# A change to a kernel

A Trainium2 kernel in raw Bass. Each change is traced through the code before it is run; then its result is given, and at the end why.

## The inputs

From the reference program:

~~~python
kernel_name = 'mk_prb_d2_jaxref_r4_c7d531'
~~~

The reference program's inputs, by name, type and shape:

~~~text
L0_attn_hidden_states: float32 [4, 1024, 256]
L0_attn_alpha: float32 [1, 1, 256]
L0_attn_fc_w: float32 [256, 256]
L0_attn_fc_b: float32 [256]
L0_attn_fc_r_w: float32 [256, 256]
L0_attn_fc_r_b: float32 [256]
L0_attn_fc_i_w: float32 [256, 256]
L0_attn_fc_i_b: float32 [256]
L0_attn_fc_gate_w: float32 [256, 256]
L0_attn_fc_gate_b: float32 [256]
L0_attn_norm_w: float32 [256]
L0_attn_norm2_w: float32 [256]
L0_attn_mlp_gate_w: float32 [768, 256]
L0_attn_mlp_gate_b: float32 [768]
L0_attn_mlp_fc_w: float32 [768, 256]
L0_attn_mlp_fc_b: float32 [768]
L0_attn_out_w: float32 [256, 768]
L0_attn_out_b: float32 [256]
L0_ffn_fast_b: float32 [16, 16]
L0_ffn_w_fc: float32 [1024, 256]
L0_ffn_w_proj: float32 [256, 1024]
L0_ffn_u: float32 [1024, 16]
L0_ffn_v: float32 [16, 256]
L0_ffn_gate: float32 []
L1_attn_norm_w: float32 [256]
L1_attn_skip_w: float32 [512, 256]
L1_attn_in_w: float32 [512, 256]
L1_attn_conv_w: float32 [512, 4]
L1_attn_conv_b: float32 [512]
L1_attn_wd1: float32 [64, 512]
L1_attn_wd2: float32 [512, 64]
L1_attn_wd2_b: float32 [512]
L1_attn_wB: float32 [16, 512]
L1_attn_wC: float32 [16, 512]
L1_attn_A_log: float32 [512, 16]
L1_attn_W_D: float32 [512]
L1_attn_out_w: float32 [256, 512]
L1_ffn_gate_w: float32 [256, 8]
L1_ffn_gate_b: float32 [8]
L1_ffn_w1: float32 [8, 256, 2048]
L1_ffn_b1: float32 [8, 2048]
L1_ffn_w2: float32 [8, 1024, 256]
L1_ffn_b2: float32 [8, 256]
~~~

## The kernel

This version passes the check below. Parts that the changes do not touch are left out, as marked.

~~~python
from contextlib import ExitStack
import concourse.bass as bass
from concourse import mybir
P = 128
F32 = mybir.dt.float32
F32R = mybir.dt.float32r
BF16 = mybir.dt.bfloat16
I32 = mybir.dt.int32
U32 = mybir.dt.uint32
ALU = mybir.AluOpType
ACT = mybir.ActivationFunctionType
AX_X = mybir.AxisListType.X
NTOK = 4096
SEQ = 1024
D = 256
KD = D // P
T = 512
NCH = NTOK // T
CPS = SEQ // T
SUB = T // P
MLP = 768
KM = MLP // P
HID = 1024
KH = HID // P
# ... lines 25 to 39 left out
    pool.affine_select(out=tile[:, :], in_=tile[:, :], compare_op=ALU.not_equal, fill=1.0, base=0,
                       pattern=[[-1, P]], channel_multiplier=1).then_inc(done, 1)
NE = 8
TOPK = 2
FF = 1024
KF = FF // P
NJ = NTOK // P
NPICK = TOPK * NJ
S = 256
# ... lines 49 to 52 left out
FMS = 4
def layer0(nc, dram):
    order = ([f"F{m}" for m in range(FMS)] + ["MS"] + [f"F{m}" for m in range(FMS, KH)]
             + [g for m in range(KM) for g in (f"MG{m}", f"MF{m}")] + ["O0", "O1"]
             + ["XT0", "XT1", "HT0", "HT1", "R0", "R1", "I0", "I1", "H0", "H1", "GA0", "GA1"]
             + ["N0", "N1", "Q0", "Q1", "L"])
# ... lines 59 to 61 left out
    with ExitStack() as ctx:
        def sb(name, shape, dt=F32):
            return ctx.enter_context(nc.sbuf_tensor(name, shape, dt))
        def sem(name):
            return ctx.enter_context(nc.semaphore(name))
        bank = [ctx.enter_context(nc.psum_tensor(f"bank{i}", [P, T], F32)) for i in range(BANKS)]
# ... lines 68 to 73 left out
        brow = sb("brow", [P, D])
# ... lines 75 to 82 left out
        ident = sb("ident", [P, P])
# ... lines 84 to 87 left out
        sp = sb("sp", [P, 3, KD])
# ... lines 89 to 101 left out
        seen = sb("seen", [P, SUB])
# ... lines 103 to 127 left out
        carry = sb("carry", [P, KD])
        keep = sb("keep", [P, 1])
# ... lines 130 to 151 left out
        s_scan = sem("s_scan")
        s_carry = sem("s_carry")
# ... lines 154 to 163 left out
        def wait_filled(eng, g, c):
            b, i = place[g]
            eng.wait_ge(filled[b], c * uses + (uses + i + 1))
# ... lines 167 to 254 left out
        def _(act):
# ... lines 256 to 284 left out
            def decay(c):
                for k in range(KD):
                    wait_drained(act, f"R{k}", c)
                    if k == 0:
                        act.wait_ge(s_scan, (c + 1) * KD + KD)
                    act.activation(aT[:, k], rT[:, k], ACT.Exp, scale=ca[:, k:k + 1]).then_inc(s_a, 1)
            project(-1)
            decay(-1)
            with act.Fori(0, NCH) as c:
# ... lines 294 to 301 left out
                for m in range(KM):
# ... lines 303 to 306 left out
                    inc_drained(act.activation(mg[:, m % 2], ps(g)[:], ACT.Gelu,
                                               bias=vec[:, V0["mg_b"] + m:V0["mg_b"] + m + 1]), g)
# ... lines 309 to 315 left out
        def _(dve):
# ... lines 317 to 364 left out
            for a in range(2):
                half = slice(a * T, (a + 1) * T)
# ... lines 367 to 370 left out
            for k in range(KD):
                for a in range(2):
                    half = slice(a * T, (a + 1) * T)
# ... lines 374 to 396 left out
            def squares(c):
                for k in range(KD):
                    dve.wait_ge(s_a, c * KD + (KD + k + 1))
                    dve.tensor_tensor(qT[:, k], aT[:, k], aT[:, k], ALU.mult).then_inc(s_a2, 1)
                for k in range(KD):
                    wait_drained(dve, f"XT{k}", c)
                    dve.tensor_tensor(hs2[:, k], f32(xnTh[:, k]), f32(xnTl[:, k]), ALU.add).then_inc(s_xsum, 1)
            dve.sem_inc(s_scan, KD)
            dve.sem_inc(s_rinv, 1)
            dve.sem_inc(s_carry, 3)
# ... lines 407 to 413 left out
            with dve.Fori(0, NCH) as c:
                for k in range(KD):
                    dve.wait_ge(s_q, c * KD + (k + 1))
                    wait_drained(dve, f"H{k}", c - 1)
                    dve.tensor_tensor(tT[:, k], tT[:, k], qT[:, k], ALU.mult).then_inc(s_s, 1)
                for k in range(KD):
                    dve.wait_ge(s_s, c * KD + (k + 1))
                    dve.wait_ge(s_carry, c * 3 + 3)
                    dve.tensor_tensor_scan(oT[:, k], aT[:, k], tT[:, k], carry[:, k:k + 1],
                                           ALU.mult, ALU.add).then_inc(s_scan, 1)
                for k in range(KD):
                    dve.wait_ge(s_scan, c * KD + (KD + k + 1))
                    dve.tensor_scalar(carry[:, k:k + 1], oT[:, k, T - 1:T], keep[:, 0:1], None, ALU.mult).then_inc(s_carry, 1)
                dve.wait_ge(s_carry, c * 3 + 5)
                dve.tensor_scalar(keep[:], keep[:], -1.0, 1.0, ALU.mult, ALU.add).then_inc(s_carry, 1)
                for k in range(KD):
                    wait_drained(dve, f"GA{k}", c - 1)
                    dve.tensor_tensor(oT[:, k], oT[:, k], gT[:, k], ALU.mult).then_inc(s_og, 1)
                for k in range(KD):
                    dve.wait_ge(s_og, c * KD + (k + 1))
                    dve.wait_ge(s_xsum, c * KD + (k + 1))
                    dve.tensor_tensor(hs2[:, k], oT[:, k], hs2[:, k], ALU.add).then_inc(s_hs2, 1)
                for k in range(KD):
                    dve.wait_ge(s_hs2, c * KD + (k + 1))
                    dve.tensor_tensor(sq[:, k], hs2[:, k], hs2[:, k], ALU.mult).then_inc(s_sq, 1)
# ... lines 439 to 441 left out
                for k in range(KD):
                    dve.tensor_tensor(h2h[:, k], hs2[:, k], rinv[:], ALU.mult).then_inc(s_h2h, 1)
                for k in range(KD):
                    dve.tensor_tensor(sq[:, k], hs2[:, k], rinv[:], ALU.mult).then_inc(s_h2, 1)
                    dve.wait_ge(s_h2, c * KD + (k + 1))
                    dve.tensor_tensor(h2l[:, k], sq[:, k], f32(h2h[:, k]), ALU.subtract).then_inc(s_h2l, 1)
# ... lines 448 to 461 left out
                for j in range(2):
                    wait_filled(dve, f"O{j}", c)
                    inc_drained(dve.tensor_tensor(x1[:, 2 * j:2 * j + 2], ps(f"O{j}")[:].rearrange("p (s d) -> p s d", s=2),
                                                  xres[:, 2 * j:2 * j + 2], ALU.add), f"O{j}")
                turned_h(c)
                wait_drained(dve, "O0", c)
                wait_drained(dve, "O1", c)
# ... lines 469 to 477 left out
                for s in range(SUB):
                    dve.tensor_tensor(x1p[:, s], x1[:, s], xn1[:, s], ALU.add).then_inc(s_l1, 1)
# ... lines 480 to 488 left out
        def _(pe):
# ... lines 490 to 496 left out
            for a in range(2):
                for k in range(KD):
                    last = mm(bank[1 + a][:], inv_d[:], wabs[:, k, a], start=(k == 0), stop=(k == KD - 1))
            last.then_inc(p_prep, 1)
            wabs = abs_j.rearrange("p k (a n) -> p (k a) n", a=2)
            for k in range(KH):
                last = mm(bank[3][:, 0:D], inv_h[:], wabs[:, k], start=(k == 0), stop=(k == KH - 1))
            last.then_inc(p_prep, 1)
            pe.wait_ge(s_prep, LOWZ_STEP)
            for k in range(KD):
                for a in range(2):
                    last = mm(bank[4 + 2 * k + a][:], low_z[:, k * P:(k + 1) * P], low_u[:, a * T:(a + 1) * T],
                              start=True, stop=True)
            last.then_inc(p_prep, 1)
# ... lines 511 to 518 left out
            def product(g, w, cols, rhs, nk, c, ready=None):
# ... lines 520 to 525 left out
                for k in range(nk):
                    if ready is not None:
                        ready(1, k)
                    last = mm(ps(g)[:], w[0][:, k, cols], rhs[1][:, k], start=False, stop=(k == nk - 1))
                inc_filled(last, g)
            def turn(g, src, k, c):
                wait_bank(pe, g, c)
                for s in range(SUB):
                    last = pe.transpose(ps(g)[:, s * P:(s + 1) * P], src[:, s, k * P:(k + 1) * P], ident[:])
                inc_filled(last, g)
            def project(c):
# ... lines 537 to 546 left out
                for j, name in enumerate(("R", "I", "H", "GA")):
                    for m in range(KD):
                        product(f"{name}{m}", (w_ph, w_pl), slice(j * D + m * P, j * D + (m + 1) * P), (hTh, hTl), KD, c,
                                ready=h_ready if j + m == 0 else None)
            project(-1)
            for p in range(after, len(order)):
# ... lines 553 to 556 left out
            with pe.Fori(0, NCH) as c:
# ... lines 558 to 564 left out
                for m in range(KH):
                    if m == FMS:
                        wait_bank(pe, "MS", c)
                        for k in range(KD):
                            pe.wait_ge(s_sq, c * KD + (k + 1))
                            last = mm(ps("MS")[:], inv_d[:], sq[:, k], start=(k == 0), stop=(k == KD - 1))
                        inc_filled(last, "MS")
                    product(f"F{m}", (w_fh, w_fl), slice(m * P, (m + 1) * P), (xnTh, xnTl), KD, c,
                            ready=x_ready if m == 0 else None)
                for m in range(KM):
                    for j, name in enumerate(("MG", "MF")):
                        product(f"{name}{m}", (w_mh, w_ml), slice(j * MLP + m * P, j * MLP + (m + 1) * P), (h2h, h2l), KD, c,
                                ready=h2_ready if m + j == 0 else None)
                pe.wait_ge(s_hs2, c * KD + KD)
                for j in range(2):
                    wait_bank(pe, f"O{j}", c)
                    for s in (2 * j, 2 * j + 1):
                        cols = slice(s * P, (s + 1) * P)
                        out = ps(f"O{j}")[:, (s % 2) * D:(s % 2 + 1) * D]
                        for k in range(KD):
                            mm(out[:, k * P:(k + 1) * P], hs2[:, k, cols], ident[:], start=(s % 2 + k == 0), stop=False,
                               skip_group_check=True)
                        for m in range(KH):
                            if s == 0:
                                pe.wait_ge(s_fsq, c * KH + (m + 1))
                            mm(out, fT[:, m, cols], w_j[:, m], start=False, stop=False, skip_group_check=True)
                        for m in range(KM):
                            if s == 0:
                                wait_drained(pe, f"MF{m}", c)
                            last = mm(out, mT[:, m, cols], w_o[:, m], start=False, stop=(s % 2 == 1 and m == KM - 1),
                                      skip_group_check=True)
                    inc_filled(last, f"O{j}")
# ... lines 597 to 603 left out
                for s in range(SUB):
                    for k in range(KD):
                        if s == 0:
                            wait_drained(pe, f"N{k}", c)
                        last = mm(ps("L")[:, s * 8:(s + 1) * 8], xn1T[:, k, s * P:(s + 1) * P], gw[:, k],
                                  start=(k == 0), stop=(k == KD - 1))
                inc_filled(last, "L")
LOWZ_STEP = 1 + 2 * KD + 3 + 1
PREP_STEPS = LOWZ_STEP + 2 * (2 + 4 * KD) + 2 + 4 * KH + 2 * KD
E_IN = 512
KE = E_IN // P
NST = 16
DR = 64
TAPS = 4
PAD = TAPS - 1
NSEQ = NTOK // SEQ
V1 = {}
_at = 0
for _name, _n in (("norm_w", KD), ("conv_w", KE * TAPS), ("conv_b", KE), ("dt_b", KE), ("A_log", KE * NST),
                  ("W_D", KE)):
    V1[_name] = _at
# ... lines 625 to 657 stand in the diff
        w_x = sb("w_x", [P, KE, DR + 2 * NST])
        w_dt = sb("w_dt", [DR, E_IN])
        w_out = sb("w_out", [P, KE, D])
# ... lines 661 to 671 stand in the diff
        dl = [sb(f"dl{h}", [P, KE, T]) for h in range(2)]
# ... lines 673 to 685 stand in the diff
        w_in, xr_in, mo_out, b_out = sem("w_in"), sem("xr_in"), sem("mo_out"), sem("b_out")
        b_in = [sem(f"b_in{i}") for i in range(2)]
        dst_in = sem("dst_in")
        rows_in, picks_out = [sem(f"rows_in{i}") for i in range(2)], [sem(f"picks_out{i}") for i in range(2)]
        s_id, s_sel, s_pad, s_prep, s_A = sem("s_id"), sem("s_sel"), sem("s_pad"), sem("s_prep"), sem("s_A")
        filled, drained = sem("filled"), sem("drained")
        s_xp, s_pk, s_sum, s_cv, s_silu = sem("s_xp"), sem("s_pk"), sem("s_sum"), sem("s_cv"), sem("s_silu")
        s_row, s_ez, s_ln, s_wm, s_c, s_lw, s_dl, s_ux = (sem("s_row"), sem("s_ez"), sem("s_ln"), sem("s_wm"), sem("s_c"),
# ... lines 694 to 700 stand in the diff
        def wait_drained(eng, g, p):
            eng.wait_ge(drained, turn[g, p] + 1)
        def conv_w(e, k):
            at = V1["conv_w"] + e * TAPS + k
            return vec[:, at:at + 1]
        def column(name, e):
            return vec[:, V1[name] + e:V1[name] + e + 1]
        def region(p, e):
            at = PAD + (p % 2) * T
            return xpad[:, e, at:at + T]
        w_loads = [(w_si[:], dram["w_si"]), (w_x[:, :, 0:DR], dram["w_x"][:, :, 2 * NST:2 * NST + DR]),
                   (w_x[:, :, DR:DR + 2 * NST], dram["w_x"][:, :, 0:2 * NST]), (w_dt[:], dram["w_dt"]),
                   (w_out[:], dram["w_out"]), (vec[:], dram["vec1"])]
        @block.sync
        def _(sp):
            sp.dma_start(xr[:], dram["xrT"][0:P]).then_inc(xr_in, 16)
            sp.dma_start(dst[:], dram["dst"]).then_inc(dst_in, 16)
            for tile, src in w_loads:
                sp.dma_start(tile, src).then_inc(w_in, 16)
            def load_rows(j):
                if j >= NJ:
                    return
                if j >= 2:
                    sp.wait_ge(picks_out[j % 2], 16 * TOPK * (j // 2))
                sp.dma_start(rows[:, j % 2], dram["xn1"][j * P:(j + 1) * P, :]).then_inc(rows_in[j % 2], 16)
            load_rows(0)
            load_rows(1)
            def load_xr(p):
                wait_filled(sp, "SK3", p - 1)
# ... lines 730 to 739 stand in the diff
                src = bT[p:p + 1, j * NG:(j + 1) * NG, :].to_broadcast([P, NG, T])
                sp.dma_start(bb[:, G % 2], src).then_inc(b_in[G % 2], 16)
            def store_rows(p, j):
                wait_drained(sp, f"O{j}", p)
                at = T + p * T + 2 * j * P
# ... lines 745 to 771 stand in the diff
        @block.gpsimd
# ... lines 773 to 781 stand in the diff
                taps = pk[:, e % 2]
                pool.wait_ge(s_pk, (p * KE + e + 1) * TAPS)
# ... lines 784 to 823 stand in the diff
                if k == 0:
                    pool.wait_ge(rows_in[j % 2], 16 * (j // 2 + 1))
                at = k * NJ + j
# ... lines 827 to 841 stand in the diff
        def _(act):
            act.wait_ge(w_in, 16 * len(w_loads))
            act.activation(A[:], vec[:, V1["A_log"]:V1["A_log"] + KE * NST], ACT.Exp).then_inc(s_prep, 1)
            act.wait_ge(s_id, 2)
            for e in range(KE):
                act.activation(diag[:, e], ident[:], ACT.Copy, scale=column("W_D", e)).then_inc(s_diag, 1)
            def take_in(p, e):
                wait_filled(act, f"IN{e}", p)
                act.activation(region(p, e), rb[:], ACT.Copy).then_inc(drained, 1)
            def taps(p, e, half):
                wait_drained(act, f"IN{e}", p)
                if p >= 1:
                    act.wait_ge(s_dl, p)
                if p * KE + e >= 2:
                    act.wait_ge(s_cv, p * KE + e - 1)
                at = (p % 2) * T
                for k in (0, 1) if half == 0 else (2,):
                    act.activation(pk[:, e % 2, k], xpad[:, e, at + k:at + k + T], ACT.Copy, scale=conv_w(e, k)).then_inc(s_pk, 1)
                if half == 1:
                    act.activation(pk[:, e % 2, PAD], region(p, e), ACT.Identity, scale=conv_w(e, PAD),
                                   bias=column("conv_b", e)).then_inc(s_pk, 1)
# ... lines 863 to 869 stand in the diff
                wait_drained(act, "SK3", p)
                act.activation(xs[p % 2][:], cv, ACT.Silu).then_inc(s_silu, 1)
# ... lines 872 to 886 stand in the diff
                wait_filled(act, f"O{j}", p)
# ... lines 888 to 963 stand in the diff
        def _(dve):
            dve.wait_ge(s_prep, 1)
            dve.tensor_scalar(A[:], A[:], -1.0, None, ALU.mult).then_inc(s_A, 1)
# ... lines 967 to 1008 stand in the diff
                    pe.wait_ge(drained, turn[g, p])
                if g[:2] in ("IN", "SK"):
                    e = int(g[2:])
                    if g == "IN0":
                        pe.wait_ge(xr_in, p * 16 + 16)
                    col = (E_IN if g[:2] == "IN" else 0) + e * P
                    for k in range(KD):
                        last = mm(rb[:], w_si[:, k, col:col + P], xr[:, k], start=(k == 0), stop=(k == KD - 1))
                elif g == "BD":
                    pe.wait_ge(s_silu, 2 * p + 1)
                    for e in range(KE):
                        last = mm(rb[0:DR + 2 * NST, :], w_x[:, e], xs[p % 2][:, e], start=(e == 0), stop=(e == KE - 1))
                elif g[:2] == "DT":
                    e = int(g[2:])
                    wait_drained(pe, "BD", p)
# ... lines 1024 to 1072 stand in the diff
    with ExitStack() as ctx:
        def sb(name, shape, dt=F32):
            return ctx.enter_context(nc.sbuf_tensor("r_" + name, shape, dt))
        def sem(name):
            return ctx.enter_context(nc.semaphore("r_" + name))
        ps_before = ctx.enter_context(nc.psum_tensor("r_ps_before", [P, NPICK * NE], F32))
        ps_total = ctx.enter_context(nc.psum_tensor("r_ps_total", [P, NPICK * NE], F32))
        lg = sb("lg", [P, NJ, NE])
        m8 = sb("m8", [P, NJ, 8])
        i8 = sb("i8", [P, NJ, 8], U32)
        pick = sb("pick", [P, TOPK, NJ])
        oh = sb("oh", [P, NPICK, NE])
        wts = sb("wts", [P, TOPK, NJ])
        ex = sb("ex", [P, 3, NJ])
# ... lines 1087 to 1096 left out
        base = sb("base", [P, NE])
        onesrow = ones[:, 0:NPICK]
        before = sb("before", [P, NPICK, NE])
# ... lines 1100 to 1105 left out
        block = ctx.enter_context(nc.Block())
        @block.gpsimd
        def _(pool):
            pool.memset(ones[:], 1.0).then_inc(s_c, 1)
            pool.wait_ge(s_c, 1)
            pool.affine_select(out=upper[:], in_=ones[:], compare_op=ALU.is_gt, fill=0.0, base=0, pattern=[[1, P]],
                               channel_multiplier=-1).then_inc(s_c, 1)
            pool.iota(io_e[:], pattern=[[1, NE]], base=0, channel_multiplier=0,
                      allow_small_or_imprecise_dtypes=True).then_inc(s_c, 1)
            pool.iota(io_m[:], pattern=[[S, TMAX]], base=0, channel_multiplier=0,
                      allow_small_or_imprecise_dtypes=True).then_inc(s_c, 1)
            pool.iota(io_t[:], pattern=[[1, NT]], base=0, channel_multiplier=0,
# ... lines 1118 to 1127 left out
        def _(act):
            act.wait_ge(s_d, 2 * NJ + 1)
            act.activation(ex[:, 1], ex[:, 0], ACT.Exp).then_inc(s_ex, 1)
# ... lines 1131 to 1138 left out
        def _(dve):
# ... lines 1140 to 1145 left out
            def over(row, k):
                return row.rearrange("p (o n) -> p o n", o=1).to_broadcast([row.shape[0], k, row.shape[1]])
# ... lines 1148 to 1185 left out
SPLITS = 2 * KF
D_STEPS = 2 * NJ + 3 + 3 + 1 + NE + 15
PAIRS = KF // 2
SPLITS = 2 * PAIRS
D_STEPS = 2 * NJ + 3 + 3 + 1 + NE + 15
def experts(nc, dram):
    with ExitStack() as ctx:
        def sb(name, shape, dt=F32):
            return ctx.enter_context(nc.sbuf_tensor("e_" + name, shape, dt))
        def sem(name):
            return ctx.enter_context(nc.semaphore("e_" + name))
        NS = S // P
        HR = 4
        TURN_AT, ROWS_AT = 2, 4
        turned = [ctx.enter_context(nc.psum_tensor(f"e_turned{i}", [P, KD, S], F32)) for i in range(2)]
        hbank = [ctx.enter_context(nc.psum_tensor(f"e_h{i}", [P, 2, S], F32)) for i in range(HR)]
        obank = [ctx.enter_context(nc.psum_tensor(f"e_o{i}", [P, NS, D], F32)) for i in range(2)]
        ident = sb("ident", [P, P])
# ... lines 1204 to 1223 left out
        s_turn, s_xT, s_h, s_sg, s_ac, s_o, s_y = (sem("turn"), sem("xT"), sem("h"), sem("sg"), sem("ac"), sem("o"),
                                                   sem("y"))
        block = ctx.enter_context(nc.Block())
        H0, AC0, AL0, AH0, O0, WL0, Y0, X0 = 2 * KF, KF, KF, KF, 2 * KF, 2 * SPLITS, 3, 2
# ... lines 1228 to 1238 left out
        def piece(w, mm):
            return w[:].rearrange("p k (j n) -> p k j n", j=2)[:, :, :, 2 * mm * P:(2 * mm + 2) * P]
# ... lines 1241 to 1244 left out
        def _(sp):
# ... lines 1246 to 1253 left out
            def load_rows(t, i):
                sp.wait_ge(s_turn, t + 1)
                sp.dma_start(xg[i][:], dram["xg"][bass.ds(t * S, S), :].rearrange("(s p) d -> p s d", p=P)).then_inc(x_in[i], 16)
# ... lines 1257 to 1261 left out
            def load_b2(t, i):
                e = sp.value_load(tex[0:1, bass.ds(t, 1)], min_val=0, max_val=NE - 1)
                sp.wait_ge(s_y, t + (Y0 - 1))
                sp.wait_ge(tex_in, 16)
                sp.dma_start(b2[i][:], dram["b2"][bass.ds(e, 1), :].to_broadcast([P, D])).then_inc(b2_in[i], 16)
            def store(t, i):
                sp.wait_ge(s_y, t + (Y0 + 1))
# ... lines 1269 to 1302 left out
        def _(act):
# ... lines 1304 to 1318 left out
            def tile(t, g, i, follows):
                act.wait_ge(b1_in[i], g * 16 + 16)
                for m in range(KF):
                    act.wait_ge(s_h, t * KF + (H0 + m + 1))
                    act.wait_ge(s_ac, t * KF + (AC0 + m - 1))
                    act.activation(sg[:, m % 2], hbank[m % HR][:, 1], ACT.Silu,
                                   bias=b1[i][:, KF + m:KF + m + 1]).then_inc(s_sg, 1)
# ... lines 1326 to 1439 left out
        def sb(name, shape, dt=F32):
            return ctx.enter_context(nc.sbuf_tensor("c_" + name, shape, dt))
        def sem(name):
            return ctx.enter_context(nc.semaphore("c_" + name))
# ... lines 1444 to 1450 left out
        s_add, s_y1, s_y2 = sem("add"), sem("y1"), sem("y2")
# ... lines 1452 to 1546 left out
~~~

## The check

Each version is built for the chip and then run in the instruction-level simulator with its race detector on. The run must end, and the outputs must be finite and agree with the reference within bounds. A version can fail by a data race, a semaphore race, a deadlock, NaN or inf, wrong values, a read of memory that it has not written, or a refusal by the build. The simulator fills memory that was never written with NaN and refuses most reads of bytes that still belong to an earlier tile.

## Change 1, to the kernel above

~~~diff
--- before.py
+++ after.py
@@ -625,33 +625,31 @@
     _at += _n
 NV1 = _at
 def mamba(nc, dram):
-    NB = 3
+    HALF = KE // 2
+    NB = 5
+    NA = 4
     NG = 4
-    STEPS = NCH * NST
+    NU = 2 * NST
+    STEPS = NCH * NU
     C0 = DR + NST
-    TOP, MID = 0, 1
-    ahead = {(n, MID): [g] for n, g in enumerate(("SK0", "SK1", "SK2", "SK3", "O0", "BD", "DT0", "DT1", "DT3", "O1",
-                                                  "IN0"))}
-    ahead |= {(12 + e, MID): [f"IN{e + 1}"] for e in range(KE - 1)}
-    TAKEN = [(11, 1), (13, 0), (14, 0), (15, 0)]
-    ahead[8, TOP] = ["DT2"]
-    def chunk_of(g, q, n):
-        p = q - 1 if g[0] == "O" else q + 2 if n >= 10 else q + 1
+    AHEAD = 3
+    ahead = {0: "SK0", 2: "SK1", 4: "SK2", 6: "SK3", 8: "O0", 10: "BD", 12: "DT0", 14: "DT1", 16: "DT2", 18: "DT3", 20: "O1",
+             22: "IN0", 24: "IN1", 26: "IN2", 28: "IN3"}
+    def chunk_of(g, q):
+        p = q - 1 if g[0] == "O" else q + 2 if g[:2] == "IN" else q + 1
         return p if 0 <= p < NCH else None
-    slots = [(-2, n) for n in range(10, NST)] + [(q, n) for q in range(-1, NCH) for n in range(NST)]
-    order = [(g, chunk_of(g, q, n)) for q, n in slots for at in (TOP, MID) for g in ahead.get((n, at), [])
-             if chunk_of(g, q, n) is not None]
+    slots = [(-2, n) for n in range(22, NU)] + [(q, n) for q in range(-1, NCH) for n in range(NU)]
+    order = [(ahead[n], chunk_of(ahead[n], q)) for q, n in slots if n in ahead and chunk_of(ahead[n], q) is not None]
     order += [("O0", NCH - 1), ("O1", NCH - 1)]
     turn = {key: k for k, key in enumerate(order)}
-    HALF = KE // 2
     bT = nc.dram_tensor("scratch_bT", (NCH, NST, T), F32, kind="Internal").ap()
     with ExitStack() as ctx:
         def sb(name, shape, dt=F32):
             return ctx.enter_context(nc.sbuf_tensor("m_" + name, shape, dt))
         def sem(name):
             return ctx.enter_context(nc.semaphore("m_" + name))
-        y = ctx.enter_context(nc.psum_tensor("m_y", [P, KE, T], F32))
-        da = [ctx.enter_context(nc.psum_tensor(f"m_da{i}", [P, T], F32)) for i in range(2)]
+        y = ctx.enter_context(nc.psum_tensor("m_y", [P, HALF, T], F32))
+        da = [ctx.enter_context(nc.psum_tensor(f"m_da{i}", [P, T], F32)) for i in range(NA)]
         cb = ctx.enter_context(nc.psum_tensor("m_cb", [P, T], F32))
         rb = ctx.enter_context(nc.psum_tensor("m_rb", [P, T], F32))
         w_si = sb("w_si", [P, KD, 2 * E_IN])
@@ -661,11 +659,13 @@
         vec = sb("vec", [P, NV1])
         A = sb("A", [P, KE * NST])
         ident = sb("ident", [P, P])
-        sel = sb("sel", [DR + 2 * NST, NST])
+        sel = sb("sel", [3 * 2 * NST, NST], BF16)
         xr = sb("xr", [P, KD, T])
         xpad = sb("xpad", [P, KE, PAD + 2 * T])
         spare = sb("spare", [P, 4, KE, T])
-        y1, cv, ez, w, lw = spare[:, 0], spare[:, 1], spare[:, 1], spare[:, 2], spare[:, 3]
+        cv, ez, w, lw = spare[:, 1], spare[:, 1], spare[:, 2], spare[:, 3]
+        y1 = [[spare[:, 0, 0:HALF], spare[:, 0, HALF:KE]], [sb("y1", [P, HALF, T])[:]] * 2]
+        bcr = spare[DR:DR + 2 * NST, 1, KE - 1]
         pk = spare[:, 2:4]
         xs = [sb(f"xs{h}", [P, KE, T]) for h in range(2)]
         sk = [sb(f"sk{h}", [P, KE, T]) for h in range(2)]
@@ -673,13 +673,15 @@
         ux = [sb(f"ux{h}", [P, KE, T]) for h in range(2)]
         drb = sb("drb", [DR + 2 * NST, T])
         dr = drb[0:DR]
-        brow = [drb[DR:DR + 2 * NST], sb("brow1", [2 * NST, T])[:]]
+        brow = drb[DR:DR + 2 * NST]
+        bc3 = [sb(f"bc3{h}", [3 * 2 * NST, T], BF16) for h in range(2)]
+        bc2 = spare[DR:DR + 2 * NST, 1, KE - 2].bitcast(BF16)[:, 0:T]
         diag = sb("diag", [P, KE, P])
         bb = sb("bb", [P, 2, NG, T])
-        work = sb("work", [P, NB + 2, KE, T])
-        bx, hc = work[:, 0:NB], work[:, NB:NB + 2]
+        work = sb("work", [P, NB + 4, HALF, T])
+        bx, hc = work[:, 0:NB], work[:, NB:NB + 4]
         rows = sb("rows", [P, 2, D])
-        hh = sb("hh", [P, KE, T])
+        hh = sb("hh", [P, 2, HALF, T])
         mo = sb("mo", [P, 2, D])
         dst = sb("dst", [P, NPICK], I32)
         carry = sb("carry", [P, NST, KE])
@@ -694,7 +696,8 @@
                                                          sem("s_lw"), sem("s_dl"), sem("s_ux"))
         s_exp, s_bx, s_cb, s_scan, s_carry, s_hc, s_y = (sem("s_exp"), sem("s_bx"), sem("s_cb"), sem("s_scan"), sem("s_carry"),
                                                          sem("s_hc"), sem("s_y"))
-        s_y1, s_diag = sem("s_y1"), sem("s_diag")
+        s_y1, s_diag, s_hi, s_res, s_mid, s_low = (sem("s_y1"), sem("s_diag"), sem("s_hi"), sem("s_res"), sem("s_mid"),
+                                                   sem("s_low"))
         block = ctx.enter_context(nc.Block())
         def wait_filled(eng, g, p):
             eng.wait_ge(filled, turn[g, p] + 1)
@@ -730,10 +733,12 @@
                 sp.dma_start(xr[:], dram["xrT"][p * P:(p + 1) * P]).then_inc(xr_in, 16)
             def store_b(p):
                 sp.wait_ge(s_row, p + 1)
-                sp.dma_start(bT[p], brow[p % 2][0:NST]).then_inc(b_out, 16)
-            def load_b(p, j):
-                G = p * NST // NG + j
-                if j == 0:
+                sp.dma_start(bT[p], brow[0:NST]).then_inc(b_out, 16)
+            def load_b(G):
+                p, j = G // 8, G % 4
+                if p >= NCH:
+                    return
+                if G % 8 == 0:
                     sp.wait_ge(b_out, 16 * (p + 1))
                 if G >= 2:
                     sp.wait_ge(s_bx, (G - 1) * NG)
@@ -745,27 +750,29 @@
                 sp.dma_start(dram["mo"][at:at + 2 * P, :].rearrange("(s p) d -> p s d", p=P), mo[:]).then_inc(mo_out, 16)
             load_xr(1)
             store_b(0)
-            load_b(0, 0)
-            load_b(0, 1)
+            load_b(0)
+            load_b(1)
             for q in range(NCH):
-                load_b(q, 2)
+                load_b(8 * q + 2)
+                load_rows(SUB * q + 2)
                 if q + 2 < NCH:
                     load_xr(q + 2)
-                load_rows(SUB * q + 2)
+                load_b(8 * q + 3)
+                load_b(8 * q + 4)
+                load_rows(SUB * q + 3)
+                if q > 0:
+                    store_rows(q - 1, 0)
                 if q + 1 < NCH:
                     store_b(q + 1)
-                if q > 0:
-                    store_rows(q - 1, 0)
-                load_b(q, 3)
-                load_rows(SUB * q + 3)
-                if q + 1 < NCH:
-                    load_b(q + 1, 0)
+                load_b(8 * q + 5)
+                load_b(8 * q + 6)
+                load_rows(SUB * q + 4)
+                load_b(8 * q + 7)
                 if q > 0:
                     store_rows(q - 1, 1)
-                load_rows(SUB * q + 4)
-                if q + 1 < NCH:
-                    load_b(q + 1, 1)
+                load_b(8 * q + 8)
                 load_rows(SUB * q + 5)
+                load_b(8 * q + 9)
             store_rows(NCH - 1, 0)
             store_rows(NCH - 1, 1)
             sp.wait_ge(mo_out, 32 * NCH)
@@ -773,9 +780,9 @@
         def _(pool):
             identity(pool, ident, s_id)
             pool.memset(sel[:], 0.0).then_inc(s_sel, 1)
-            for k, at in enumerate((0, DR)):
+            for k in range(3):
                 pool.wait_ge(s_sel, k + 1)
-                pool.affine_select(out=sel[:], in_=sel[:], compare_op=ALU.not_equal, fill=1.0, base=-(at + NST),
+                pool.affine_select(out=sel[:], in_=sel[:], compare_op=ALU.not_equal, fill=1.0, base=-(2 * NST * k + NST),
                                    pattern=[[-1, NST]], channel_multiplier=1).then_inc(s_sel, 1)
             pool.memset(xpad[:, :, 0:PAD], 0.0).then_inc(s_pad, 1)
             def conv(p, e):
@@ -784,40 +791,57 @@
                 pool.tensor_tensor(taps[:, 0:2], taps[:, 0:2], taps[:, 2:4], ALU.add).then_inc(s_sum, 1)
                 pool.wait_ge(s_sum, p * KE + e + 1)
                 pool.tensor_tensor(cv[:, e], taps[:, 0], taps[:, 1], ALU.add).then_inc(s_cv, 1)
+            def alone(q, n):
+                pool.wait_ge(s_cv, (q + 2) * KE)
+                if q >= 0:
+                    pool.wait_ge(s_bx, min(q * NU + n + AHEAD + 1, STEPS))
             def extra(q, n):
                 p = q + 1
-                if n == NST - 1 and q + 2 < NCH:
+                if n == NU - 2 and 0 <= q + 2 < NCH:
                     conv(q + 2, 0)
                 if p >= NCH or p < 0:
                     return
-                if n in (0, 2, 3):
-                    conv(p, n if n else 1)
-                if n == 11:
+                if n in (0, 5, 7):
+                    conv(p, (0, 5, 7).index(n) + 1)
+                if n == 13:
+                    pool.wait_ge(s_row, p + 1)
+                    pool.wait_ge(s_hi, p + 1)
+                    alone(q, n)
+                    pool.tensor_tensor(bcr, brow, bc3[p % 2][DR:DR + 2 * NST], ALU.subtract).then_inc(s_res, 1)
+                    pool.wait_ge(s_res, p + 1)
+                if n == 15:
+                    pool.wait_ge(s_mid, 2 * p + 2)
+                    alone(q, n)
+                    pool.tensor_tensor(bc3[p % 2][0:2 * NST], bcr, bc2, ALU.subtract).then_inc(s_low, 1)
+                    pool.wait_ge(s_low, p + 1)
+                if n == 23:
                     pool.wait_ge(s_wm, 2 * p + 2)
                     pool.tensor_tensor(w, ez, w, ALU.subtract).then_inc(s_c, 1)
-                if n == 12:
+                if n == 25:
                     pool.wait_ge(s_c, p + 1)
                     pool.wait_ge(s_ln, p + 1)
                     pool.tensor_tensor(lw, lw, w, ALU.add).then_inc(s_lw, 1)
+                if n == 26:
                     pool.wait_ge(s_lw, p + 1)
                     pool.tensor_tensor(dl[p % 2][:], lw, dl[p % 2][:], ALU.add).then_inc(s_dl, 1)
-                if n == 13:
+                if n == 27:
                     pool.wait_ge(s_dl, p + 1)
                     pool.wait_ge(s_silu, 2 * p + 1)
                     pool.tensor_tensor(ux[p % 2][:], dl[p % 2][:], xs[p % 2][:], ALU.mult).then_inc(s_ux, 1)
-            def inputs(g):
-                q, n = g // NST, g % NST
+            def inputs(u):
+                q, n = u // NU, u % NU
                 if n == 0:
                     pool.wait_ge(s_ux, q + 1)
                 if n % NG == 0:
-                    G = g // NG
+                    G = u // NG
                     pool.wait_ge(b_in[G % 2], 16 * (G // 2 + 1))
-                if g >= NB:
-                    pool.wait_ge(s_scan, (g - NB + 1) * KE)
-                slot = bb[:, (g // NG) % 2, n % NG:n % NG + 1]
-                pool.tensor_tensor(bx[:, g % NB], ux[q % 2][:], slot.to_broadcast([P, KE, T]), ALU.mult).then_inc(s_bx, 1)
-            extra(-2, NST - 1)
-            for n in range(NST - 1):
+                if u >= NB:
+                    pool.wait_ge(s_scan, (u - NB + 1) * HALF)
+                cols = slice(HALF * (n // NST), HALF * (n // NST + 1))
+                slot = bb[:, (u // NG) % 2, n % NG:n % NG + 1]
+                pool.tensor_tensor(bx[:, u % NB], ux[q % 2][:, cols], slot.to_broadcast([P, HALF, T]), ALU.mult).then_inc(s_bx, 1)
+            extra(-2, NU - 2)
+            for n in range(NU - 2):
                 extra(-1, n)
             def spread_rows(a):
                 j, k = a // TOPK, a % TOPK
@@ -827,15 +851,15 @@
                 pool.indirect_dma_start(dram["xg"][:, :], bass.IndirectOffsetOnAxis(ap=dst[:, at:at + 1], axis=0),
                                         rows[:, j % 2, :], None).then_inc(picks_out[j % 2], 16)
             pool.wait_ge(dst_in, 16)
-            inputs(0)
-            inputs(1)
-            extra(-1, NST - 1)
-            for g in range(STEPS):
-                if g + 2 < STEPS:
-                    inputs(g + 2)
-                if g % 2 == 0:
-                    spread_rows(g // 2)
-                extra(g // NST, g % NST)
+            for u in range(AHEAD):
+                inputs(u)
+            extra(-1, NU - 2)
+            for u in range(STEPS):
+                if u + AHEAD < STEPS:
+                    inputs(u + AHEAD)
+                if u % 4 == 2:
+                    spread_rows(u // 4)
+                extra(u // NU, u % NU)
             for i in range(2):
                 pool.wait_ge(picks_out[i], 16 * NPICK // 2)
         @block.scalar
@@ -863,7 +887,7 @@
             def take_skip(p, e):
                 wait_filled(act, f"SK{e}", p)
                 if p >= 2:
-                    act.wait_ge(s_y1, p - 1)
+                    act.wait_ge(s_y1, 2 * (p - 1))
                 act.activation(sk[p % 2][:, e], rb[:], ACT.Copy).then_inc(drained, 1)
             def silu(p):
                 act.wait_ge(s_cv, (p + 1) * KE)
@@ -872,15 +896,25 @@
                 act.activation(sk[p % 2][:], sk[p % 2][:], ACT.Silu).then_inc(s_silu, 1)
             def take_rows(p):
                 wait_filled(act, "BD", p)
+                if p >= 1:
+                    act.wait_ge(b_out, 16 * p)
+                    act.wait_ge(s_low, p)
                 if p >= 2:
-                    act.wait_ge(s_cb, (p - 1) * NST)
-                    act.wait_ge(b_out, 16 * (p - 1))
-                act.activation(brow[p % 2], rb[DR:DR + 2 * NST], ACT.Copy).then_inc(s_row, 1)
+                    act.wait_ge(s_cb, (p - 1) * NU)
+                act.activation(brow, rb[DR:DR + 2 * NST], ACT.Copy).then_inc(s_row, 1)
+                act.activation(bc3[p % 2][DR:DR + 2 * NST, :], rb[DR:DR + 2 * NST], ACT.Copy).then_inc(s_hi, 1)
                 act.activation(dr, rb[0:DR], ACT.Copy).then_inc(drained, 1)
+            def take_rest(p):
+                act.wait_ge(s_res, p + 1)
+                act.activation(bc2, bcr, ACT.Copy).then_inc(s_mid, 1)
+                act.wait_ge(s_mid, 2 * p + 1)
+                act.activation(bc3[p % 2][2 * NST:4 * NST, :], bc2, ACT.Copy).then_inc(s_mid, 1)
             def take_step(p, e):
                 wait_filled(act, f"DT{e}", p)
+                if e == HALF:
+                    act.wait_ge(s_low, p + 1)
                 if p >= 2:
-                    act.wait_ge(s_exp, (p - 1) * NST * KE)
+                    act.wait_ge(s_exp, (p - 1) * NU * HALF)
                 act.activation(dl[p % 2][:, e], rb[:], ACT.Relu, bias=column("dt_b", e))
                 act.activation(ez[:, e], rb[:], ACT.Abs, bias=column("dt_b", e)).then_inc(drained, 1)
             def take_out(p, j):
@@ -888,76 +922,74 @@
                 if 2 * p + j >= 1:
                     act.wait_ge(mo_out, 16 * (2 * p + j))
                 act.activation(mo[:], rb[:].rearrange("p (s d) -> p s d", s=2), ACT.Copy).then_inc(drained, 1)
-            def extra(q, n, half):
+            def extra(q, n):
                 p, p2 = q + 1, q + 2
                 if 0 <= p2 < NCH:
-                    if (n, half) in TAKEN:
-                        take_in(p2, TAKEN.index((n, half)))
-                    if n >= 14:
-                        taps(p2, n - 14, half)
+                    if n in (25, 27, 29, 31):
+                        take_in(p2, (n - 25) // 2)
+                    if 28 <= n < 32:
+                        taps(p2, (n - 28) // 2, n % 2)
                 if 0 <= p < NCH:
-                    if 1 <= n < 3:
-                        taps(p, n + 1, half)
-                    if 1 <= n < 5 and half == 0:
-                        take_skip(p, n - 1)
-                    if n == 4 and half == 1:
+                    if n in (3, 4, 5, 6):
+                        taps(p, 2 + (n - 3) // 2, (n - 3) % 2)
+                    if n in (2, 4, 6, 8):
+                        take_skip(p, (n - 2) // 2)
+                    if n == 9:
                         silu(p)
-                    if n == 6 and half == 0:
+                    if n == 12:
                         take_rows(p)
-                    if n in (7, 8):
-                        take_step(p, 2 * (n - 7) + half)
-                    if n == 9:
+                    if n == 14:
+                        take_rest(p)
+                    if n in (15, 17, 19, 21):
+                        take_step(p, (n - 15) // 2)
+                    if n in (18, 22):
+                        half = (n - 18) // 4
                         wait_drained(act, f"DT{2 * half + 1}", p)
                         both = ez[:, HALF * half:HALF * (half + 1)]
                         act.activation(both, both, ACT.Exp, scale=-1.0).then_inc(s_ez, 1)
-                    if n == 10:
+                    if n == 22:
                         act.wait_ge(s_ez, 2 * p + 2)
-                        if half == 1:
-                            act.wait_ge(s_wm, 2 * p + 1)
-                        act.activation(w, ez if half == 0 else w, ACT.Identity, bias=1.0 - 2.0 * half).then_inc(s_wm, 1)
-                    if n == 11 and half == 0:
+                        act.activation(w, ez, ACT.Identity, bias=1.0).then_inc(s_wm, 1)
+                    if n == 23:
+                        act.wait_ge(s_wm, 2 * p + 1)
+                        act.activation(w, w, ACT.Identity, bias=-1.0).then_inc(s_wm, 1)
                         act.activation(lw, ez, ACT.Ln, bias=1.0).then_inc(s_ln, 1)
-                if q > 0 and (n, half) in ((5, 0), (10, 1)):
-                    take_out(q - 1, half)
-            def decay(g, e):
-                q, n = g // NST, g % NST
-                if n == 0 and e == 0:
+                if q > 0 and n in (10, 23):
+                    take_out(q - 1, n // 23)
+            def decay(u, i):
+                q, n = u // NU, u % NU
+                if n == 0 and i == 0:
                     act.wait_ge(s_dl, q + 1)
                     act.wait_ge(s_A, 1)
-                if g * KE + e >= 2:
-                    act.wait_ge(s_scan, g * KE + e - 1)
-                at = e * NST + n
-                act.activation(da[e % 2][:], dl[q % 2][:, e], ACT.Exp, scale=A[:, at:at + 1]).then_inc(s_exp, 1)
-            def keep(g, j):
-                q, n = g // NST, g % NST
+                d = u * HALF + i
+                if d >= NA:
+                    act.wait_ge(s_scan, d - NA + 1)
+                e = HALF * (n // NST) + i
+                at = e * NST + n % NST
+                act.activation(da[d % NA][:], dl[q % 2][:, e], ACT.Exp, scale=A[:, at:at + 1]).then_inc(s_exp, 1)
+            def keep(u):
+                q, n = u // NU, u % NU
                 if q % 2 == 0:
-                    act.wait_ge(s_scan, g * KE + HALF * (j + 1))
+                    act.wait_ge(s_scan, (u + 1) * HALF)
                     if q >= 2:
-                        act.wait_ge(s_scan, ((q - 1) * NST + n + 1) * KE)
-                    cols = slice(HALF * j, HALF * (j + 1))
-                    act.activation(carry[:, n, cols], hh[:, cols, T - 1], ACT.Copy).then_inc(s_carry, 1)
+                        act.wait_ge(s_scan, (u - NU + 1) * HALF)
+                    j = n // NST
+                    act.activation(carry[:, n % NST, HALF * j:HALF * (j + 1)], hh[:, u % 2, :, T - 1], ACT.Copy).then_inc(s_carry, 1)
             act.wait_ge(s_pad, 1)
-            for q, n in slots[:4 + NST]:
-                for half in range(2):
-                    extra(q, n, half)
-            decay(0, 0)
-            decay(0, 1)
-            for g in range(STEPS):
-                q, n = g // NST, g % NST
-                decay(g, 2)
-                keep(g, 0)
-                decay(g, 3)
-                if g == 0:
-                    for n1 in (14, 15):
-                        for half in range(2):
-                            extra(-1, n1, half)
-                extra(q, n, 0)
-                if g + 1 < STEPS:
-                    decay(g + 1, 0)
-                keep(g, 1)
-                if g + 1 < STEPS:
-                    decay(g + 1, 1)
-                extra(q, n, 1)
+            for q, n in slots[:10 + NU - 4]:
+                extra(q, n)
+            for u in range(2):
+                decay(u, 0)
+                decay(u, 1)
+            for n in range(NU - 4, NU):
+                extra(-1, n)
+            for u in range(STEPS):
+                if u + 2 < STEPS:
+                    decay(u + 2, 0)
+                keep(u)
+                if u + 2 < STEPS:
+                    decay(u + 2, 1)
+                extra(u // NU, u % NU)
             for j in range(2):
                 take_out(NCH - 1, j)
         @block.vector
@@ -967,42 +999,45 @@
             for k in range(KD):
                 dve.tensor_scalar(w_si[:, k], w_si[:, k], vec[:, V1["norm_w"] + k:V1["norm_w"] + k + 1], None,
                                   ALU.mult).then_inc(s_prep, 1)
-            def finish(p):
-                dve.wait_ge(s_y, (p + 1) * NST)
-                if p >= 1:
-                    wait_filled(dve, "O1", p - 1)
+            def finish(p, j):
+                u = p * NU + (j + 1) * NST
+                dve.wait_ge(s_y, u)
+                if p >= 2 - j:
+                    wait_filled(dve, "O1", p - 2 + j)
                 dve.wait_ge(s_silu, 2 * p + 2)
-                dve.tensor_tensor(y1, y[:], sk[p % 2][:], ALU.mult).then_inc(s_y1, 1)
-            for g in range(STEPS):
-                q, n = g // NST, g % NST
-                dve.wait_ge(s_bx, g + 1)
-                for j in range(2):
-                    cols = slice(HALF * j, HALF * (j + 1))
-                    if g >= 1:
-                        dve.wait_ge(s_hc, 2 * (g - 1) + j + 1)
-                    if g >= 1 and ((g - 1) // NST) % 2 == 0:
-                        gc = (g - 1) // NST // 2 * NST + (g - 1) % NST
-                        dve.wait_ge(s_carry, 2 * gc + j + 1)
-                    for e in range(cols.start, cols.stop):
-                        dve.wait_ge(s_exp, g * KE + e + 1)
-                        dve.tensor_tensor_scan(hh[:, e], da[e % 2][:], bx[:, g % NB, e],
-                                               0.0 if q % 2 == 0 else carry[:, n, e:e + 1], ALU.mult, ALU.add).then_inc(s_scan, 1)
-                    if n == 0 and j == 1 and q > 0:
-                        finish(q - 1)
-                    dve.wait_ge(s_cb, g + 1)
-                    dve.wait_ge(s_scan, g * KE + cols.stop)
-                    if g >= 2:
-                        dve.wait_ge(s_y, g - 1)
-                    dve.tensor_tensor(hc[:, g % 2, cols], hh[:, cols],
-                                      cb[:].rearrange("p (o t) -> p o t", o=1).to_broadcast([P, HALF, T]), ALU.mult).then_inc(s_hc, 1)
-            finish(NCH - 1)
+                dve.tensor_tensor(y1[j][p % 2], y[:], sk[p % 2][:, HALF * j:HALF * (j + 1)], ALU.mult).then_inc(s_y1, 1)
+            for u in range(STEPS):
+                q, n = u // NU, u % NU
+                j = n // NST
+                dve.wait_ge(s_bx, u + 1)
+                if u >= 2:
+                    dve.wait_ge(s_hc, u - 1)
+                if u >= 2 and ((u - 2) // NU) % 2 == 0:
+                    dve.wait_ge(s_carry, (u - 2) // NU // 2 * NU + (u - 2) % NU + 1)
+                for i in range(HALF):
+                    d = u * HALF + i
+                    e = HALF * j + i
+                    dve.wait_ge(s_exp, d + 1)
+                    dve.tensor_tensor_scan(hh[:, u % 2, i], da[d % NA][:], bx[:, u % NB, i],
+                                           0.0 if q % 2 == 0 else carry[:, n % NST, e:e + 1], ALU.mult, ALU.add).then_inc(s_scan, 1)
+                dve.wait_ge(s_cb, u + 1)
+                dve.wait_ge(s_scan, (u + 1) * HALF)
+                if u >= 4:
+                    dve.wait_ge(s_y, u - 3)
+                dve.tensor_tensor(hc[:, u % 4], hh[:, u % 2],
+                                  cb[:].rearrange("p (o t) -> p o t", o=1).to_broadcast([P, HALF, T]), ALU.mult).then_inc(s_hc, 1)
+                if n == 0 and q > 0:
+                    finish(q - 1, 1)
+                if n == NST:
+                    finish(q, 0)
+            finish(NCH - 1, 1)
         @block.tensor
         def _(pe):
             mm = pe.matmul
             pe.wait_ge(w_in, 16 * len(w_loads))
             pe.wait_ge(s_prep, 1 + KD)
             pe.wait_ge(s_id, 2)
-            pe.wait_ge(s_sel, 3)
+            pe.wait_ge(s_sel, 4)
             pe.wait_ge(s_diag, KE)
             def piece(g, p):
                 if turn[g, p] > 0:
@@ -1024,49 +1059,47 @@
                     last = mm(rb[:], w_dt[:, e * P:(e + 1) * P], dr, start=True, stop=True)
                 else:
                     j = int(g[1:])
-                    pe.wait_ge(s_y1, p + 1)
+                    pe.wait_ge(s_y1, 2 * p + 2)
                     for s in (2 * j, 2 * j + 1):
                         for e in range(KE):
-                            last = mm(rb[:, (s % 2) * D:(s % 2 + 1) * D], y1[:, e, s * P:(s + 1) * P], w_out[:, e],
+                            last = mm(rb[:, (s % 2) * D:(s % 2 + 1) * D], y1[e // HALF][p % 2][:, e % HALF, s * P:(s + 1) * P], w_out[:, e],
                                       start=(e == 0 and s % 2 == 0), stop=(e == KE - 1 and s % 2 == 1), skip_group_check=True)
                 last.then_inc(filled, 1)
-            def pieces(q, n, at):
-                for g in ahead.get((n, at), []):
-                    p = chunk_of(g, q, n)
+            def pieces(q, n):
+                if n in ahead:
+                    p = chunk_of(ahead[n], q)
                     if p is not None:
-                        piece(g, p)
-            def spread(g):
-                q, n = g // NST, g % NST
+                        piece(ahead[n], p)
+            def spread(u):
+                q, n = u // NU, u % NU
                 if n == 0:
-                    pe.wait_ge(s_row, q + 1)
-                if g >= 1:
-                    pe.wait_ge(s_hc, 2 * g)
-                mm(cb[:], sel[DR * (1 - q % 2):, n:n + 1][0:2 * NST].to_broadcast([2 * NST, P]), brow[q % 2], start=True, stop=True).then_inc(s_cb, 1)
-            for q, n in slots[:6 + NST]:
-                pieces(q, n, TOP)
-                pieces(q, n, MID)
+                    pe.wait_ge(s_low, q + 1)
+                    pe.wait_ge(s_hi, q + 1)
+                    pe.wait_ge(s_mid, 2 * q + 2)
+                if u >= 1:
+                    pe.wait_ge(s_hc, u)
+                at = n % NST
+                mm(cb[:], sel[:, at:at + 1].to_broadcast([3 * 2 * NST, P]), bc3[q % 2][:], start=True, stop=True).then_inc(s_cb, 1)
+            for q, n in slots[:10 + NU]:
+                pieces(q, n)
             spread(0)
-            for g in range(STEPS):
-                q, n = g // NST, g % NST
-                pieces(q, n, TOP)
-                if n == 0:
-                    pieces(q, n, MID)
-                    pe.wait_ge(s_hc, 2 * g + 2)
-                    spread(g + 1)
-                    if q > 0:
-                        pe.wait_ge(s_y1, q)
+            for u in range(STEPS):
+                q, n = u // NU, u % NU
+                j = n // NST
+                pe.wait_ge(s_hc, u + 1)
+                if u + 1 < STEPS:
+                    spread(u + 1)
+                if n % NST == 0:
+                    if u > 0:
+                        pe.wait_ge(s_y1, u // NST)
                     pe.wait_ge(s_silu, 2 * q + 1)
-                    for e in range(KE):
-                        mm(y[:, e], diag[:, e], xs[q % 2][:, e], start=True, stop=False)
-                for j in range(2):
-                    pe.wait_ge(s_hc, 2 * g + j + 1)
-                    if j == 1 and n > 0 and g + 1 < STEPS:
-                        spread(g + 1)
-                    for e in (HALF * j, HALF * j + 1):
-                        last = mm(y[:, e], ident[:], hc[:, g % 2, e], start=False, stop=(n == NST - 1))
-                    if j == 0 and n > 0:
-                        pieces(q, n, MID)
+                    for i in range(HALF):
+                        e = HALF * j + i
+                        mm(y[:, i], diag[:, e], xs[q % 2][:, e], start=True, stop=False)
+                for i in range(HALF):
+                    last = mm(y[:, i], ident[:], hc[:, u % 4, i], start=False, stop=(n % NST == NST - 1))
                 last.then_inc(s_y, 1)
+                pieces(q, n)
             for j in range(2):
                 piece(f"O{j}", NCH - 1)
 def routing(nc, dram):
~~~

### Trace

**Step 1. Hunks in order.**
- Header: units are now half-chunk states, NU=32, STEPS=256. `NB` goes to 5, `NA=4`, `AHEAD=3`, and `ahead` becomes one piece per slot.
- PSUM: `y` [P,2,T], `da` ×4, `cb`, `rb`.
- SBUF: `sel` bf16 on 96 rows, `y1` split in three halves, `bcr` and `bc2` laid over `spare[:,1]`, one `brow`, `bc3` ×2, `work` of 9 half slots, `hh` of 2 slots.
- Semaphores: `s_hi`, `s_res`, `s_mid`, `s_low` are new.
- sync: `load_b(G)`, new order of loads and stores.
- gpsimd: three selects, `alone`, residual steps at n=13 and 15, `inputs` per unit, scatter at `u % 4 == 2`.
- scalar: new slots, `take_rest`, `decay` two units ahead, one `keep` per unit.
- vector: one half per unit, `finish(p, j)`.
- tensor: bf16 `spread`, `y` restarted every 16 units, `pieces` last.

**Step 2. Space.** A [P,T] fp32 bank is 2 KiB, so PSUM takes 2+4+1+1 = 8 banks, as 4+2+1+1 did. In SBUF, `work` falls from 40960 to 36864 bytes, `brow1` frees 2048, `y1` adds 4096, `bc3` adds 2048, and `sel` shrinks by 32. The net is no growth.

**Step 3. Does the three-way split give C back?** `sel` gets 1.0 at rows 32k+16+n for k=0,1,2. Its RAW waits are `s_sel` 1,2,3, and PE waits 4 = 1+3. The high part is in `bc3[64:96]` (ACT copy), the middle in 32:64, the low in 0:32. Row 16+n of each block is C's row n, because `store_b` takes `brow[0:NST]` for B. Both matmul operands are bf16 with K=96, and the sum is in fp32 PSUM. Three 8-bit significands cover fp32's 24 bits, so values hold.

**Step 4. Do `bcr` and `bc2` trample `cv`/`ez`?** `bcr` is block 3 and `bc2` block 2, partitions 64–95. `silu(p)` reads `cv` at ACT n=9. Pool writes `bcr` at n=13 after `s_row >= p+1`, incremented at ACT n=12, behind silu in a FIFO engine. `take_rest` (n=14) waits `s_res`. ACT then writes ez[0] and ez[1] at n=15,17, outside the overlay. ez[2] at n=19 is held by `if e == HALF: act.wait_ge(s_low, p + 1)`, incremented after Pool's last read. `bc2` read by the second ACT copy has `s_mid >= 2p+1`, and Pool's read has 2p+2. The overlay is ordered.

**Step 5. Pool output on other partitions.** The low part is read on 64–95 and written on 0–31. The Trainium skill's GPSIMD page warns that consecutive Pool instructions do not synchronise the cores. Before it, `alone` waits `s_bx >= u+4`; inputs(u+3) was just issued, so the count is reachable. `s_cv >= (q+2)*4` is reached at n=7. After it comes `wait_ge(s_low, p+1)`. At q=-1 `alone` waits only for `s_cv >= 4`, and no `bx` exists. Whether Pool may shift by quadrants the Trainium skill does not say directly; it remains a small risk.

**Step 6. `brow` and `bc3` reuse.** `take_rows(p)` waits `b_out >= 16p` (store p-1 landed), `s_low >= p` (Pool done reading `brow`), and for p≥2 `s_cb >= 32(p-1)`, all spreads of chunk p-2. For p=2 that is 32, units 0–31. PE's spread of a chunk's first unit waits `s_low`, `s_hi`, `s_mid`. These match.

**Step 7. Rings.**
- `da`: d=4 waits `s_scan >= 1`, scan 0 done.
- `bx`: u=5 waits `s_scan >= 2`, unit 0's two scans.
- `hh`: u=2 waits `s_hc >= 1` and `s_carry >= 1`. At u=64 the carry check uses unit 62, an odd chunk, so none is needed. At u=33 it uses unit 31 and waits 32.
- `hc`: u=4 waits `s_y >= 1`, unit 0 consumed.
- `carry` overwrite at q=2 waits `(u-31)*2`, the scans of unit u-32, its last reader.
- `cb`: spread(u+1) waits `s_hc >= u+1`.

**Step 8. `y` and `y1`.** At u=16 PE waits `s_y1 >= 1`; DVE's finish(0,0) waits `s_y >= 16`, reached by PE's unit 15. At u=32 the wait is 2, finish(0,1), whose `s_y >= 32` is met. DVE issues finish after hc(u), which PE needs first and gets, so no circle forms. `y1[0]` alternates two slots and waits O1(p-2). `y1[1]` is single and waits O1(p-1). O pieces wait `2p+2`. At p=7, `s_y1` reaches 16. `sk` reuse waits `2(p-1)`, both finishes of p-2.

**Step 9. The piece chain against the lookahead.** PE n=14 (DT1) needs DT0 drained, at ACT n=15. That ACT slot follows `keep(15)` and so may need scan 15. Scan 15 comes after hc(14), which needs cb 14, issued in PE's unit 13. It also needs exps issued in ACT's unit 13 and `bx` from Pool's unit 12. DT2 n=16/ACT 17, DT3 18/19, O1 20/21, IN0 22/23, IN1 24/25, IN2 26/27 and IN3 28/29 each have the same one-slot gap. Spread precedes pieces, so each is reachable. ACT's drain order 2,4,6,8,10,12,15,…,31 equals PE's turn order.

**Step 10. Convolution and step size.** taps(p,0) at n=28 waits `s_dl >= p`, Pool n=26. conv(p,0) at n=30 needs ACT 28–29; conv 1 at n=0 needs 30–31; conv 2 at n=5 needs 3–4; conv 3 at n=7 needs 5–6. silu at 9 needs `s_cv` 4(p+1). `w`: n=22 writes ez+1 after `s_ez` 2p+2, n=23 subtracts 1 after `s_wm` 2p+1, and Pool waits 2p+2. `ux` comes at n=27, before inputs(32) at n=29.

**Step 11. SP queue.** For q=0: load_rows(2) waits for the scatter at u=6, and Pool has group 2 for inputs(9). Group 3 is first needed at u=9. load_rows(3) waits u=14, needing group 4 for inputs(17), loaded before. load_rows(4) waits u=22, needing group 6, loaded. load_rows(5) waits u=30, needing group 8, which `load_b(8q+8)` loads after `store_b(1)`. load_xr(2) waits SK3 of chunk 1 at PE n=6. The scatter runs 64 = NPICK times. `b_out` and `picks_out` waits always ask for everything issued so far.

**Step 12. Prologue.** ACT runs 38 slots through (-1,27), then four exps with d<4 and no scan wait, then n=28–31. PE's IN3(1) waits IN2, taken at ACT n=29, which needs nothing from the main loop. Pool's conv(1,0) waits taps at 28–29. The order is live.

**Step 13. Weighing.** No count, slot or order was found broken. The riskiest new access is Pool's low-part write into `bc3[0:32]` from partitions 64–95, closed by `alone(q, n)` before and `pool.wait_ge(s_low, p + 1)` after. What remains is operand legality there and in the width-changing bitcast. The forecast is a pass.

Verdict before the run: it passes the check (chance of passing: 82 in 100).

### Result

The version failed with a data race.

~~~text
RaceCondition: Serialization hazard (Pool instruction with Q7 core 4 reading SBUF partitions 64-79 then Pool instruction with Q7 core 0 reading SBUF partitions 64-79): the earlier instruction completes at semaphore $171 >= 16 and engine Pool has only waited for $171 >= 0 when the current instruction issues; two Q7 cores both reading, or both writing, the same 16 SBUF partitions at the same time can corrupt data and hang the Pool engine (seen on trn2 hardware). Make the Pool engine wait for the earlier instruction's completion before it issues the current one.
Earlier instruction:
I-1956 :  PL DMACopy out=[dt.float32@scratch_xg_set:[[256, 9984], [1, 256]]] in=[dt.float32@m_rows_set+256:[[512, 128], [1, 256]], dt.int32@m_dst_set+1:[[64, 128], [1, 1]], R[Pool_last_index_1954]] queue=qPoolDynamic mode=Copy oob_is_err=True cce_op=AluOpType.bypass single_packet=False ant_dge_precooked=False  update:S[m_picks_out1]+=16
Current instruction:
I-1968 :  PL TensorTensor wait:S[m_s_bx]>=17 out=[dt.float32@m_spare_set+527872:[[8192, 32], [1, 512]]] in=[dt.float32@m_drb_set+32768:[[512, 32], [1, 512]], dt.bfloat16@m_bc31_set+32768:[[512, 32], [1, 512]]] op=AluOpType.subtract  update:S[m_s_res]++1
~~~

## Trying a fix

The message pairs a scatter with the first residual subtraction. The destination offset `m_dst_set+1` and `picks_out1` give j=1, k=0, so the scatter is `spread_rows(2)`, issued at u=10. The subtraction writes `bcr` from `bc31` with `s_bx>=17`, so q=0, n=13. Its operands start at partition 64, so Q7 core 0 reads partitions 64-79, which core 4 reads for the scatter. The change added these shifted subtractions; its `alone` waits for `s_cv` and `s_bx` but for no scatter. The n=15 subtraction has the same gap, after the scatter at u=14. A repair must wait for every scatter issued: by n=13 that is 8q+3, split 4q+2 and 4q+1 over the two semaphores; by n=15, 4q+2 each. Waiting inside `alone` covers both subtractions and keeps the schedule.

~~~diff
--- before.py
+++ after.py
@@ -796,4 +796,6 @@
                 if q >= 0:
                     pool.wait_ge(s_bx, min(q * NU + n + AHEAD + 1, STEPS))
+                    pool.wait_ge(picks_out[0], 16 * (4 * q + 2))
+                    pool.wait_ge(picks_out[1], 16 * (4 * q + (n - 11) // 2))
             def extra(q, n):
                 p = q + 1
~~~

Both subtractions now start only after every scatter issued before them has completed, and the later Pool work already waits for `s_res` or `s_low`. Each wait counts exactly the increments issued so far, so no uncounted increment races and no future scatter is awaited. For q=-1 no scatter exists and nothing is added. No space changes. The remaining risk is a second fault behind this early stop, in the rings or the bf16 split; a pass is likely. Chance of passing: 80 in 100.

The patched version passed the check.

The run confirms the added waits: the version passes in the simulator; it was not run on a chip. They cure the fault, since each subtraction now follows real scatter completions. The `picks_out[0]` wait repeats what `load_rows(SUB * q + 2)` and the `b_in` wait for `load_b(8 * q + 3)` already force; the `picks_out[1]` wait is the new order. Given up is the overlap of scatter and subtraction. No run tested the n=15 wait alone.

## Why change 1 failed

The rule is the check's own: two Q7 cores may not both read, or both write, the same 16 partitions at once, and cores are counted from an operand's start partition. Before the change, the printed Pool compute operands start at partition 0, so each core stays on its own partitions and needs no wait for a scatter. The hazard is real on trn2: it can corrupt data and hang the Pool engine.

The trace in hindsight. Step 5 went wrong. It took up only the low-part subtraction at n=15, which reads partitions 64–95 and writes 0–31, and cited the warning that Q7 cores are not synchronised. It did not put the question to the n=13 subtraction, whose three operands all start at partition 64; Step 4 had looked at that one only for the overlay. Of `alone` it checked only that the counts could be reached, and it reduced the partition offset to a question of operand legality.

Listing Pool's instructions from u=10 to n=13, with the semaphore that each increments, would have left the scatter's `picks_out` without a wait.

Step 11 counted the same scatters, but only for SP's row loads and the semaphore totals. Step 13 then called the low-part write closed by `alone`; that subtraction comes one unit after scatter a=3 and was open in the same way by the code, though no run showed it separately.

To carry over. When a change gives a Pool compute instruction an operand that starts off partition 0, list every Pool instruction that can still be running beside it, issued before or after it, indirect DMAs included. For each pair in which different cores both read, or both write, the same 16 partitions, check that Pool issues the later one only after the earlier one's completion, by its own wait on that semaphore, by a chain of waits that leads to it, or by an explicit drain.
